# A change to a kernel

A Trainium2 kernel in Tile. Each change is traced through the code before it is run; then its result is given, and at the end why.

## The inputs

From the reference program:

~~~python
kernel_name = 'mk_conv_preact_d4_conv_nhwc128_a823c6'
~~~

The reference program's inputs, by name, type and shape:

~~~text
x: float32 [4, 56, 56, 128]
L0_conv_wq: float32 [128, 128]
L0_conv_bq: float32 [128]
L0_conv_wk: float32 [128, 128]
L0_conv_bk: float32 [128]
L0_conv_wv: float32 [128, 128]
L0_conv_bv: float32 [128]
L0_conv_wo: float32 [128, 128]
L0_conv_bo: float32 [128]
L0_conv_w1: float32 [128, 512]
L0_conv_b1: float32 [512]
L0_conv_w2: float32 [512, 128]
L0_conv_b2: float32 [128]
L0_conv_g1: float32 [128]
L0_conv_be1: float32 [128]
L0_conv_g2: float32 [128]
L0_conv_be2: float32 [128]
L1_conv_w_in: float32 [128, 512]
L1_conv_conv_w: float32 [3, 3, 1, 256]
L1_conv_conv_b: float32 [256]
L1_conv_w_xproj: float32 [256, 40]
L1_conv_w_dt: float32 [8, 256]
L1_conv_b_dt: float32 [256]
L1_conv_A_log: float32 [256, 16]
L1_conv_D_param: float32 [256]
L1_conv_ln_w: float32 [256]
L1_conv_ln_b: float32 [256]
L1_conv_w_out: float32 [256, 128]
L2_conv_kernel: float32 [3, 3, 128, 128]
L2_conv_bias: float32 [128]
L2_conv_offset_w: float32 [3, 3, 128, 18]
L2_conv_offset_b: float32 [18]
L3_conv_wq: float32 [128, 128]
L3_conv_bq: float32 [128]
L3_conv_wk: float32 [128, 128]
L3_conv_bk: float32 [128]
L3_conv_wv: float32 [128, 128]
L3_conv_bv: float32 [128]
L3_conv_wo: float32 [128, 128]
L3_conv_bo: float32 [128]
L3_conv_w1: float32 [128, 512]
L3_conv_b1: float32 [512]
L3_conv_w2: float32 [512, 128]
L3_conv_b2: float32 [128]
L3_conv_g1: float32 [128]
L3_conv_be1: float32 [128]
L3_conv_g2: float32 [128]
L3_conv_be2: float32 [128]
~~~

## The kernel

This version passes the check below. Parts that the changes do not touch are left out, as marked.

~~~python
import math
from contextlib import ExitStack
import numpy as np
import concourse.bass as bass
import concourse.tile as tile
from concourse import mybir
from concourse._compat import with_exitstack
F32 = mybir.dt.float32
F32R = mybir.dt.float32r
I32 = mybir.dt.int32
AF = mybir.ActivationFunctionType
ALU = mybir.AluOpType
AX = mybir.AxisListType
PSUM = bass.MemoryType.PSUM
DRAM = bass.MemoryType.DRAM
P = 128
HW = 56
L = HW * HW
CH = 448
NCK = L // CH
NH = 4
DK = P // NH
SCALE = 1.0 / math.sqrt(DK)
WS = 7
SHIFT = 3
NWIN = HW // WS
# ... lines 27 to 31 left out
QB = 112
NTB = L // QB
LP = NKB * KB
MW = 512
KW = L // MW * MW
NST = 16
SC = 224
TB = 28
# ... lines 40 to 44 left out
NX = DTR + 2 * NST
KK = 9
TR = HW + 2
def _swin_cols():
    return [("wq", 128), ("wk", 128), ("wv", 128), ("wo", 128),
            ("w1", 512), ("w2", 512), ("b1", 4), ("bq", 1), ("bk", 1),
            ("bv", 1), ("bo", 1), ("b2", 1), ("g1", 1), ("be1", 1), ("g2", 1), ("be2", 1)]
COLS = {
    "C": [("ident", 128), ("gmat", 128), ("center1", 128), ("center2", 128), ("others2", 128), ("ones1", 1), ("ones2", 1), ("lo", 1), ("dmask", TB), ("halves", HW), ("base", 2 * KK * NTB)],
    "L0": _swin_cols(),
    "L1": [("w_in", 512), ("w_xproj", 2 * NX), ("w_out", 256), ("conv_w", 18), ("conv_b", 2), ("b_dt", 2),
           ("A_log", 2 * NST), ("D", 2), ("ln_w", 2), ("ln_b", 2), ("w_dt", 256)],
    "L2": [("kernel", KK * 128), ("offset_w", KK * 18), ("bias", 1), ("offset_b", 1)],
    "L3": _swin_cols(),
}
def _offsets(cols):
    at, n = {}, 0
    for name, w in cols:
        at[name] = (n, w)
        n += w
    return at, n
class _Net:
    def __init__(self, ctx, tc, x, packs, out):
        self.tc, self.nc, self.x_in, self.out = tc, tc.nc, x, out
        self.B = x.shape[0]
        nc = self.nc
        wp = ctx.enter_context(tc.tile_pool(name="weights", bufs=1))
        self.keep = wp
        self.w = {}
        for i, (layer, cols) in enumerate(COLS.items()):
            at, n = _offsets(cols)
            t = wp.tile([P, n], F32, tag=f"w_{layer}", name=f"w_{layer}")
            (nc.sync if i % 2 == 0 else nc.scalar).dma_start(t, packs[layer])
            self.w[layer] = {name: t[:, o : o + k] for name, (o, k) in at.items()}
        c = self.w["C"]
        self.ident, self.gmat = c["ident"], c["gmat"]
        self.ones = {1: c["ones1"], 2: c["ones2"]}
        self.center = {1: (c["center1"],), 2: (c["center2"], c["others2"])}
        self.sel = wp.tile([P, KB], F32R, tag="sel", name="sel")
        nc.vector.memset(self.sel.bitcast(F32), 0.0)
        for h in range(NH):
            nc.vector.memset(self.sel[h * DK : h * DK + 2, :].bitcast(F32), 1.0)
        self.ident2 = wp.tile([64 + NX, NX], F32R, tag="ident2", name="ident2")
        nc.vector.memset(self.ident2.bitcast(F32), 0.0)
        for k in (0, 64):
            nc.vector.tensor_copy(self.ident2[k : k + NX, :], self.ident[:NX, :NX])
        self.one32 = wp.tile([P, DK], F32, tag="one32", name="one32")
        nc.vector.memset(self.one32, 1.0)
# ... lines 93 to 104 stand in the diff
        nc.tensor.matmul(pm[:, 0:1], lhsT=self.gmat, rhs=mv[:, 0:1], start=True, stop=True)
        mean = sb.tile([P, 1], F32, tag="gn_mean", name="gn_mean")
        nc.vector.tensor_copy(mean, pm[:, 0:1])
        dv = sb.tile([P, 1], F32, tag="gn_dv", name="gn_dv")
        nc.vector.tensor_sub(dv, mv[:, 0:1], mean)
        nc.vector.scalar_tensor_tensor(dv, dv, dv, mv[:, 1:2], ALU.mult, ALU.add)
        pv = ps.tile([P, 512], F32, tag="mm", name="gn_pv")
        nc.tensor.matmul(pv[:, 0:1], lhsT=self.gmat, rhs=dv, start=True, stop=True)
        rstd = sb.tile([P, 1], F32, tag="gn_rstd", name="gn_rstd")
        nc.scalar.activation(rstd, pv[:, 0:1], AF.Sqrt, bias=self.eps)
        nc.vector.reciprocal(rstd, rstd)
        return mean, rstd
    def gn_apply(self, out, x, gn):
        self.nc.vector.tensor_scalar(out, x, gn[0], gn[1], ALU.subtract, ALU.mult)
    def ln_center(self, xs, bank):
        n, wd = len(xs), xs[0].shape[-1]
        pcs = []
        for j in range(n):
            pcs.append(bank("ln_pc"))
            for i in range(n):
                self.nc.tensor.matmul(pcs[j][:, :wd], lhsT=self.center[n][i != j], rhs=xs[i], start=(i == 0), stop=(i == n - 1))
        return pcs
    def ln_spread(self, sq, bank, sb):
        nc, n, k = self.nc, sq.shape[1], sq.shape[2] // QB
        pv = bank("ln_pv")
        for i in range(k):
            for j in range(n):
                nc.tensor.matmul(pv[:QB, i : i + 1], lhsT=sq[:, j, i * QB : (i + 1) * QB], rhs=self.ones[n][:, 0:1], start=(j == 0), stop=(j == n - 1))
        rs = sb.tile([QB, k], F32, tag="ln_rs", name="ln_rs")
        nc.scalar.activation(rs, pv[:QB, :k], AF.Sqrt, bias=self.eps[:QB])
        nc.vector.reciprocal(rs, rs)
        return rs
    def ln_rows(self, dst, rs, bank):
        nc, k = self.nc, rs.shape[1]
        pb = bank("ln_pb")
# ... lines 140 to 156 stand in the diff
        with self.tc.tile_pool(name=f"prep_{layer}", bufs=1, space=PSUM) as ps:
            p = ps.tile([P, 512], F32, tag="mm", name="prep")
            nc.tensor.matmul(p[:, 0:1], lhsT=w["wo"], rhs=w["bv"], start=True, stop=True)
            nc.vector.tensor_add(boe, p[:, 0:1], w["bo"])
        w["boe"] = boe
    def window_pieces(self, wi):
        r0 = wi * WS + SHIFT
        cut = min(WS, HW - r0)
        rows = [(0, cut, r0)] + ([(cut, WS, 0)] if cut < WS else [])
        cc = HW - ((NWIN - 1) * WS + SHIFT)
        cols = [(0, NWIN - 1, 0, WS, SHIFT), (NWIN - 1, NWIN, 0, cc, HW - cc), (NWIN - 1, NWIN, cc, WS, 0)]
        for ra, rb, y in rows:
            for wa, wb, ca, cb, xx in cols:
                yield (slice(wa, wb), slice(ra, rb), slice(ca, cb)), (y, y + rb - ra, xx, (wb - wa) * (cb - ca), cb - ca)
# ... lines 171 to 173 left out
    def windows(self, layer, x, x1, gn, sb, bank):
        nc, w = self.nc, self.w[layer]
        img = x.rearrange("p (h w) -> p h w", w=HW)
        img1 = x1.rearrange("p (h w) -> p h w", w=HW)
        n1, ng = WS * WS, NPR * NH
        order = [(wi + 3) % NWIN for wi in range(NWIN)]
        tile_of = lambda name, shape: [sb.tile([P] + shape, F32, tag=f"{name}{i}", name=f"{name}{i}", bufs=1) for i in range(2)]
        xw, qp = tile_of("xw", [NWIN, 64]), tile_of("qp", [NPR, 3, 64])
        kb, pz = tile_of("kb", [NWIN, NH, n1]), tile_of("pz", [ng, 2, 64])
        later = {}
        def keep(name, t, shape):
            later[name, t] = sb.tile([P] + shape, F32, tag=name, name=name)
            return later[name, t]
        def tokens(t):
# ... lines 188 to 190 left out
            for (a, r, c), at in self.window_pieces(order[t]):
                (nc.vector if t < 2 else nc.gpsimd).tensor_scalar(xv[:, a, r, c], self.piece(img, at), gn[0], gn[1], ALU.subtract, ALU.mult)
            if t < 2:
                for z in (qp, kb, pz):
# ... lines 195 to 199 left out
        def queries(t):
            pq = later.pop(("q", t))[:, :BAND].rearrange("p (r j k) -> p r j k", j=2, k=n1)
            for j in range(2):
                nc.scalar.activation(qp[t % 2][:, :, 2 * j, :n1], pq[:, :, j, :], AF.Identity, bias=w["bq"])
        def keys(t):
            pk = later.pop(("k", t))[:, :BAND].rearrange("p (w k) -> p w k", k=n1)
            for h in range(NH):
                rows = slice(h * DK, (h + 1) * DK)
                nc.scalar.activation(kb[t % 2][rows, :, h, :], pk[rows], AF.Identity, bias=w["bk"][rows])
# ... lines 209 to 238 left out
        def turn(t):
            for r in range(NPR):
                pt = later["pt", t, r] = bank("pt")
                for h in range(NH):
                    nc.tensor.transpose(pt[:, h * P : (h + 1) * P], pz[t % 2][:, r * NH + h].rearrange("q j k -> q (j k)"), self.ident)
        def turned(t):
            at = keep("at", t, [NPR, NH * P])
            for r in range(NPR):
                nc.scalar.copy(at[:, r], later.pop(("pt", t, r)))
        def weigh(t):
            at, v = later.pop(("at", t)), later.pop(("v", t))
            po = bank("pwo")
            for r in range(NPR):
                for h in range(NH):
                    rows = slice(h * DK, (h + 1) * DK)
                    nc.tensor.matmul(po[rows, r * P : (r + 1) * P], lhsT=v[:, r * P + h * DK : r * P + (h + 1) * DK], rhs=at[:, r, h * P : (h + 1) * P], start=True, stop=True)
            nc.vector.tensor_copy(keep("o", t, [NWIN, n1]), po.rearrange("p (w k) -> p w k", k=64)[:, :, :n1])
        def out(t):
            py = bank("pwy")
            nc.tensor.matmul(py[:, :BAND], lhsT=w["wo"], rhs=later.pop(("o", t)).rearrange("p w k -> p (w k)"), start=True, stop=True)
            pyw = py[:, :BAND].rearrange("p (w r c) -> p w r c", r=WS, c=WS)
            for (a, r, c), at in self.window_pieces(order[t]):
                nc.scalar.activation(self.piece(img1, at), pyw[:, a, r, c], AF.Identity, bias=w["boe"])
        return dict(tokens=tokens, project=project, queries=queries, keys=keys, values=values, scores=scores,
                    exponentials=exponentials, normalize=normalize, turn=turn, turned=turned, weigh=weigh, out=out)
    def attention(self, layer, x, x1, oT, sb):
        nc, tc, w = self.nc, self.tc, self.w[layer]
        ks = sb.tile([P, LP], F32, tag="ks", name="ks")
        qs = sb.tile([P, LP], F32, tag="qs", name="qs")
        nm = sb.tile([P, L], F32R, tag="nm", name="nm")
        va = sb.tile([P, NKB, P], F32, tag="va", name="va")
        kl = sb.tile([P, NH, L - KW], F32, tag="kl", name="kl")
        nc.gpsimd.memset(ks[:, L:], 0.0)
        nc.gpsimd.memset(qs[:, L:], 0.0)
        def part(c):
            return slice(c * CH, (c + 1) * CH)
        def head(h):
            return slice(h * DK, (h + 1) * DK)
        blocks = [slice(q, min(L, q + P)) for q in range(0, L, P)]
        early = 4
        xn = oT
        with tc.manual_schedule():
            def maxima_of(i, tb):
                return tb.tile([P, NH, NCK], F32, tag="mx", name="mx", bufs=6)
            def maximum(i, h, kc, mx, bank, keys):
                q = blocks[i]
                n, m = q.stop - q.start, keys.stop - keys.start
                pm = bank("pm")
                nc.tensor.matmul(pm[:, :m], lhsT=qs[head(h), q.start : q.start + P], rhs=ks[head(h), keys], start=True, stop=True)
                nc.vector.tensor_reduce(mx[:n, h, kc : kc + 1], pm[:n, :m], AX.X, ALU.max)
            def maxima_out(i, mx, bank, tb):
                q = blocks[i]
                n = q.stop - q.start
                ng = tb.tile([P, NH], F32, tag="ng", name="ng")
                nc.vector.tensor_reduce(ng[:n], mx[:n], AX.X, ALU.max, negate=True)
                yield
                n4 = tb.tile([P, NH, DK], F32, tag="n4", name="n4")
                nc.scalar.copy(n4[:n], ng[:n, :, None].to_broadcast([n, NH, DK]))
                yield
                pt = bank("pmt")
                nc.tensor.transpose(pt[:, :n], n4[:n].rearrange("q h d -> q (h d)"), self.ident[:n, :n])
                hi = tb.tile([P, P], F32R, tag="hi", name="hi")
                nc.scalar.copy(hi[:, :n], pt[:, :n])
                nc.vector.scalar_tensor_tensor(nm[:, q], hi[:, :n].bitcast(F32), self.w["C"]["lo"], pt[:, :n], ALU.mult, ALU.add)
# ... lines 303 to 309 stand in the diff
                    (pc,) = self.ln_center([x1[:, part((c + 3) % NCK)]], bank)
                    sq = tb.tile([P, 2, CH], F32, tag="ln_sq", name="ln_sq")
                    nc.scalar.activation(sq[:, 0, :], pc[:, :CH], AF.Square)
                    ln[c] = pc, sq
                def spread(c):
                    ln[c] += (self.ln_spread(ln[c][1][:, 0:1, :], bank, tb),)
                def scale(c):
                    pc, sq, rs = ln[c]
                    self.ln_rows(sq[:, 1, :], rs, bank)
                    nc.vector.tensor_mul(sq[:, 0, :], pc[:, :CH], sq[:, 1, :])
                def shift(c):
                    nc.scalar.activation(xn[:, part(c)], ln.pop(c)[1][:, 0, :], AF.Identity, bias=w["be1"], scale=w["g1"])
                def inputs(c):
                    for n, dst in (("k", ks), ("q", qs)):
                        pq = bank("ap" + n)
                        nc.tensor.matmul(pq[:, :CH], lhsT=w["w" + n], rhs=xn[:, part(c)], start=True, stop=True)
                        nc.scalar.activation(dst[:, part(c)], pq[:, :CH], AF.Identity, bias=w["b" + n])
                    pv = bank("apv")
                    new = [k for k in range(NKB) if part(c).start < min(L, (k + 1) * KB) <= part(c).stop]
                    for i, k in enumerate(new):
                        nk = min(KB, L - k * KB)
                        nc.tensor.matmul(pv[:nk, i * P : (i + 1) * P], lhsT=xn[:, k * KB : k * KB + nk], rhs=w["wv"], start=True, stop=True)
                    n = len([k for k in new if (k + 1) * KB <= L])
                    nc.scalar.copy(va[:, new[0] : new[0] + n, :].rearrange("k b c -> k (b c)"), pv[:, : n * P])
                    if n < len(new):
                        nc.scalar.copy(va[: L - new[-1] * KB, new[-1], :], pv[: L - new[-1] * KB, n * P : (n + 1) * P])
                    there = lambda i: min(L, blocks[i].stop) <= part(c).stop
                    groups.extend((i, kc) for i in range(early) for kc in range(c + 1) if there(i) and (kc == c or blocks[i].stop > part(c).start))
                mx0 = [maxima_of(i, tb) for i in range(early)]
                groups = []
                def some():
                    if groups:
                        i, kc = groups.pop(0)
                        for h in range(NH):
                            maximum(i, h, kc, mx0[i], bank, part(kc))
                def do(name, t):
                    if name in of_windows:
                        if 0 <= t < NWIN:
                            of_windows[name](t)
                    elif 0 <= t < NCK:
                        {"center": center, "spread": spread, "scale": scale, "shift": shift, "inputs": inputs}[name](t)
                for name in ("tokens", "project", "queries", "keys", "values"):
                    do(name, 0)
                do("tokens", 1)
                for u in range(NWIN + 1):
                    if u != 1:
                        do("scores", u)
                    do("out", u - 1)
                    some()
                    do("tokens", u + 2)
                    if u != 1:
                        do("exponentials", u)
                    do("center", u - 2)
                    if u != 1:
                        do("normalize", u)
                    do("project", u + 1)
                    do("spread", u - 2)
                    do("queries", u + 1)
                    do("values", u + 1)
# ... lines 369 to 390 left out
            with tc.tile_pool(name="at_sb", bufs=2) as tb, tc.tile_pool(name="at_ps", bufs=2, space=PSUM) as ps:
                bank = lambda name: ps.tile([P, 512], F32, tag="mm", name=name, bufs=7)
                todo = [[(i, kc) for i in range(early, len(blocks)) for kc in range(L // MW)] for h in range(NH)]
                total_m = sum(map(len, todo))
                mxs, left, outs, late, steps, lasts = {}, {}, [], [], [], []
# ... lines 396 to 413 left out
                def last_keys():
                    while lasts:
# ... lines 416 to 418 left out
                        pm = bank("pl")
# ... lines 420 to 460 left out
                def values(g):
# ... lines 462 to 464 left out
                    if k == 0:
                        m["po"] = ps.tile([P, 512], F32, tag="po", name="po", bufs=1)
                    src = lambda h: es[g, h // 2][:, h % 2, :]
                    for h in range(NH):
                        nc.tensor.matmul(m["po"][head(h), :CH], lhsT=va[:nk, k, head(h)], rhs=src(h)[:nk], start=(k == 0), stop=(k == NKB - 1))
                    if k in by_ones(qc):
                        pd = bank("pd")
                        ones(nk, src, pd)
                        if k == by_ones(qc)[0]:
                            m["rest"] = tb.tile([P, CH], F32, tag="rest", name="rest")
# ... lines 475 to 477 left out
                    for p in range(2):
                        es.pop((g - 1, p), None)
                    if k == NKB - 1:
                        m["ou"] = tb.tile([P, CH], F32, tag="ou", name="ou", bufs=1)
                        nc.scalar.copy(m["ou"], m["po"][:, :CH])
# ... lines 483 to 486 left out
                def invert(qc, i):
                    r = made[qc]["rest"][:, i * QB : (i + 1) * QB]
                    nc.vector.reciprocal(r, r)
                def normalize(qc):
                    m = made.pop(qc)
                    nc.gpsimd.tensor_mul(oT[:, part(qc)], m["ou"], m["rest"])
                ng = NCK * NKB
                for g in range(ng + 8):
                    qc, k = divmod(g, NKB)
                    if g < ng and k == 0 and qc >= 1:
                        while outs:
# ... lines 498 to 514 left out
                        values(g - 1)
                    if qc >= 1 and k == 4:
                        total(qc - 1)
                    if qc >= 1 and k == 7:
                        normalize(qc - 1)
                assert not made and not outs and not any(todo)
    def swin(self, layer, x, last=None):
        nc, tc, w = self.nc, self.tc, self.w[layer]
        with tc.tile_pool(name="sw1", bufs=1) as s1:
            x1 = s1.tile([P, L], F32, tag="x1", name="x1")
# ... lines 525 to 554 stand in the diff
        nc.scalar.activation(self.A, w["A_log"], AF.Exp)
        nc.vector.tensor_scalar_mul(self.A, self.A, -1.0)
        self.D4 = self.keep.tile([P, 2], F32, tag="D4", name="D4")
        nc.vector.tensor_scalar_mul(self.D4, w["D"], 4.0)
        self.xd_d = [self.dpool.tile([NX, L], F32, tag=f"xd{b}", name=f"xd_d{b}") for b in range(self.B)]
        self.dl_d = [self.dpool.tile([P, 2, L], F32, tag=f"dl{b}", name=f"dl_d{b}") for b in range(self.B)]
    def mamba(self, b, x):
        nc, tc, w = self.nc, self.tc, self.w["L1"]
        with tc.tile_pool(name="mb", bufs=1) as s1:
            xa = s1.tile([P, 2, L], F32, tag="xa", name="xa")
            gn = self.mamba_conv(b, x, xa, s1)
            ya = s1.tile([P, 2, L], F32, tag="big", name="ya")
            for j in range(2):
                nc.vector.tensor_scalar_mul(ya[:, j, :], xa[:, j, :], self.D4[:, j : j + 1])
            self.mamba_scan(b, xa, ya, s1)
            self.mamba_out(x, ya, gn)
    def mamba_conv(self, b, x, xa, s1):
        nc, tc, w = self.nc, self.tc, self.w["L1"]
        xp = s1.tile([P, 2, TR, TR], F32, tag="big", name="xp")
        nc.gpsimd.memset(xp, 0.0)
        with tc.tile_pool(name="mc", bufs=2) as sb, tc.tile_pool(name="mc_ps", bufs=2, space=PSUM) as ps:
# ... lines 576 to 582 stand in the diff
                for j in range(2):
                    pi = ps.tile([P, 512], F32, tag="mm", name="pi")
                    nc.tensor.matmul(pi[:, :CH], lhsT=w["w_in"][:, j * P : (j + 1) * P], rhs=xg, start=True, stop=True)
                    dst = xp[:, j, 1 + 8 * c : 9 + 8 * c, 1 : 1 + HW]
                    src = pi[:, :CH].rearrange("p (h w) -> p h w", w=HW)
                    if j == 0:
                        nc.scalar.copy(dst, src)
                    else:
                        nc.vector.tensor_copy(dst, src)
            def steps(c):
                cols = slice(c * CH, (c + 1) * CH)
                px = ps.tile([P, 512], F32, tag="xd", name="px", bufs=1)
                for j in range(2):
                    nc.tensor.matmul(px[:NX, :CH], lhsT=w["w_xproj"][:, j * NX : (j + 1) * NX], rhs=xa[:, j, cols], start=(j == 0), stop=(j == 1))
                xd = sb.tile([NX, CH], F32, tag="xd", name="xd")
                nc.scalar.copy(xd, px[:NX, :CH])
                nc.sync.dma_start(self.xd_d[b][:, cols], xd)
                pd = ps.tile([P, 2, 512], F32, tag="dt", name="pd", bufs=1)
                for j in range(2):
                    nc.tensor.matmul(pd[:, j, :CH], lhsT=w["w_dt"][:DTR, j * P : (j + 1) * P], rhs=xd[:DTR, :], start=True, stop=True)
                nc.sync.dma_start(self.dl_d[b][:, :, cols], self.softplus(pd[:, :, :CH], w["b_dt"], sb))
            for c in range(NCK):
                for j in range(2):
                    pc = ps.tile([P, 512], F32, tag="cv", name="pc")
                    for k in range(KK):
                        ky, kx = k // 3, k % 3
                        nc.tensor.matmul(
                            pc[:, :CH].rearrange("p (h w) -> p h w", w=HW),
# ... lines 611 to 615 left out
                    nc.scalar.activation(xa[:, j, c * CH : (c + 1) * CH], pc[:, :CH], AF.Silu, bias=w["conv_b"][:, j : j + 1])
                steps(c)
        return gn
# ... lines 619 to 625 left out
    def mamba_scan(self, b, xa, ya, s1):
# ... lines 627 to 629 left out
        with tc.tile_pool(name="ms", bufs=2) as sb, tc.tile_pool(name="ms_ps", bufs=2, space=PSUM) as ps, tc.manual_schedule():
            carry = sb.tile([P, 2, 4, NST, 2], F32, tag="carry", name="carry", bufs=1)
            nc.vector.memset(carry, 0.0)
            x2 = sb.tile([64 + NX, SC], F32R, tag="x2", name="x2", bufs=1)
            nc.gpsimd.memset(x2.bitcast(F32), 0.0)
# ... lines 635 to 637 left out
            def bank(name):
                return ps.tile([P, 512], F32, tag="mm", name=name)
            def chunk(c):
# ... lines 641 to 649 left out
                def high():
                    m["xs"] = sb.tile([NX, SC // TB, 4, TB], F32, tag="xs", name="xs", bufs=1)
# ... lines 652 to 656 left out
                    nc.gpsimd.tensor_tensor(m["xs"][:, :, 1, :], split(m["xd"]), split(m["xh"].bitcast(F32)), ALU.subtract)
# ... lines 658 to 783 left out
            def add_up(u):
# ... lines 785 to 793 left out
                if e == 1:
                    pairs.pop(q)
            def sum_out(q):
                backs[q] = sb.tile([YR, 2, P], F32, tag="ys", name="ys", bufs=6)
                nc.scalar.copy(backs[q].rearrange("r e c -> r (e c)"), sums.pop(q)[:YR, : 2 * P])
            def back(g):
                pb = made[g]["pb"] = bank("pyb")
                for r in range(2):
                    for d in range(4):
                        t = backs[4 * g + 2 * r + d // 2]
                        nc.tensor.matmul(pb[:, (2 * d + r) * HW : (2 * d + r + 1) * HW], lhsT=t[:, d % 2, :], rhs=halves, start=True, stop=True)
            def back_add(g, d):
                pb = made[g]["pb"][:, 2 * d * HW : (2 * d + 2) * HW].rearrange("p (r t) -> p r t", t=HW)
                yv = self.direction(ya[:, g % 2, :], d, 2 * (g // 2), 2)
                nc.vector.tensor_tensor(yv, yv, pb, ALU.add)
# ... lines 809 to 817 left out
            for u in range(-32, nu + 9):
# ... lines 819 to 822 left out
                for f in soon.pop(u, ()):
# ... lines 824 to 836 left out
                for f in plan.pop(u, ()):
                    f()
            assert not plan and not soon
    def softplus(self, pd, b, sb):
        nc, n = self.nc, pd.shape[-1]
        dl = sb.tile([P, 2, n], F32, tag="dl", name="dl")
        e = sb.tile([P, 2, n], F32, tag="sp_e", name="sp_e")
        u = sb.tile([P, 2, n], F32, tag="sp_u", name="sp_u")
        for j in range(2):
            nc.vector.tensor_scalar(dl[:, j, :], pd[:, j, :], b[:, j : j + 1], None, ALU.add)
        nc.vector.scalar_tensor_tensor(e, dl, -1.0, dl, ALU.mult, ALU.max)
        nc.scalar.activation(e, e, AF.Exp, scale=-1.0)
        nc.vector.tensor_scalar_add(u, e, 1.0)
        nc.vector.scalar_tensor_tensor(e, u, -1.0, e, ALU.add, ALU.subtract)
        nc.scalar.activation(u, u, AF.Ln)
        nc.vector.tensor_sub(u, u, e)
        nc.vector.scalar_tensor_tensor(dl, dl, 0.0, u, ALU.max, ALU.add)
# ... lines 854 to 878 stand in the diff
        z = self.keep.tile([116, 4 * P], F32, tag="z", name="zero")
        nc.vector.memset(z, 0.0)
        for t in self.tables:
            nc.sync.dma_start(
                t.rearrange("(a b) c -> a b c", a=116), z[:, None, :].to_broadcast([116, TR * TR // 116, 4 * P])
            )
    def deform(self, b, x):
        nc, tc, w = self.nc, self.tc, self.w["L2"]
        tab = self.tables[b]
        n2 = NTB * KK
        with tc.tile_pool(name="df", bufs=1) as s1:
            idx = s1.tile([QB, n2], I32, tag="idx", name="idx")
            wt = s1.tile([QB, n2, 4], F32, tag="wt", name="wt")
# ... lines 892 to 898 stand in the diff
                gt = sb.tile([QB, NTB, P], F32, tag="gt", name="gt")
                for t in range(0, NTB, 4):
                    pt = ps.tile([P, 512], F32, tag="mm", name="pgt")
                    for i in range(4):
                        nc.tensor.transpose(pt[:QB, i * P : (i + 1) * P], xg[:, (t + i) * QB : (t + i + 1) * QB], self.ident)
                    nc.scalar.copy(gt[:, t : t + 4, :].rearrange("q t c -> q (t c)"), pt[:QB, :])
                tv = tab.rearrange("(t r x) (k c) -> r x t k c", r=2, x=TR, k=4)
                for k in range(4):
                    for r in range(2):
                        y = r + 1 - k // 2
                        dst = tv[y % 2, 1 - k % 2 : 1 - k % 2 + HW, y // 2 : y // 2 + NTB, k, :]
                        (nc.sync, nc.scalar)[r].dma_start(dst, gt[r * HW : (r + 1) * HW, :, :])
                of = sb.tile([18, L], F32, tag="of", name="of")
                for c in range(NCK):
                    pf = ps.tile([P, 512], F32, tag="mm", name="pf")
# ... lines 914 to 922 left out
                    nc.scalar.activation(of[:, c * CH : (c + 1) * CH], pf[:18, :CH], AF.Identity, bias=w["offset_b"][:18, :])
                pt = ps.tile([P, 512], F32, tag="mm", name="pof")
                for t in range(NTB):
                    nc.tensor.transpose(pt[:QB, t * 18 : (t + 1) * 18], of[:, t * QB : (t + 1) * QB], self.ident[:18, :18])
                pos = sb.tile([QB, 2 * n2], F32, tag="pos", name="pos")
                nc.vector.tensor_add(pos, pt[:QB, : 2 * n2], self.w["C"]["base"][:QB, :])
                nc.vector.tensor_scalar(pos, pos, -1.0, float(HW), ALU.max, ALU.min)
                fi = sb.tile([QB, 2 * n2], I32, tag="fi", name="fi")
                nc.vector.tensor_copy(fi, pos)
                fl = sb.tile([QB, 2 * n2], F32, tag="fl", name="fl")
                nc.vector.tensor_copy(fl, fi)
                up = sb.tile([QB, 2 * n2], F32, tag="up", name="up")
                nc.vector.tensor_tensor(up, fl, pos, ALU.is_gt)
                nc.vector.tensor_sub(fl, fl, up)
                fr = sb.tile([QB, 2, 2 * n2], F32, tag="fr", name="fr")
                nc.vector.tensor_sub(fr[:, 1, :], pos, fl)
                nc.vector.tensor_scalar(fr[:, 0, :], fr[:, 1, :], -1.0, 1.0, ALU.mult, ALU.add)
                fl2 = fl.rearrange("q (n s) -> q n s", s=2)
                ix = sb.tile([QB, n2], F32, tag="ix", name="ix")
                nc.vector.scalar_tensor_tensor(ix, fl2[:, :, 0], float(TR), fl2[:, :, 1], ALU.mult, ALU.add)
# ... lines 943 to 947 left out
            with tc.tile_pool(name="dg", bufs=2) as sb, tc.tile_pool(name="dg_ps", bufs=2, space=PSUM) as ps:
                for c in range(NCK):
                    vt = sb.tile([P, KK, CH], F32, tag="vt", name="vt")
                    for i in range(CH // QB):
                        t = c * (CH // QB) + i
                        g = sb.tile([QB, KK, 4, P], F32, tag="g", name="g", bufs=4)
# ... lines 954 to 962 left out
                        nc.vector.tensor_tensor(gf, gf, wv[:, :, None].to_broadcast([QB, KK * 4, P]), ALU.mult)
                        nc.vector.tensor_add(g[:, :, 0:2, :], g[:, :, 0:2, :], g[:, :, 2:4, :])
                        val = sb.tile([QB, KK, P], F32, tag="val", name="val")
                        nc.vector.tensor_add(val, g[:, :, 0, :], g[:, :, 1, :])
                        for k in range(0, KK, 3):
                            pt = ps.tile([P, 3, QB], F32, tag="tr", name="pvt", bufs=3)
                            for m in range(3):
                                nc.tensor.transpose(pt[:, m, :], val[:, k + m, :], self.ident[:QB, :QB])
                            nc.scalar.copy(vt[:, k : k + 3, i * QB : (i + 1) * QB], pt)
                    po = ps.tile([P, 512], F32, tag="y", name="pdo")
                    for k in range(KK):
# ... lines 974 to 979 stand in the diff
            self.nc.sync.dma_start(x[:, cols], self.x_in[b + 1][:, cols])
    def run(self):
        x = self.x
        self.nc.sync.dma_start(x, self.x_in[0])
        self.swin_prepare("L0")
        self.swin_prepare("L3")
# ... lines 986 to 991 stand in the diff
            self.swin("L3", x, last=b)
@with_exitstack
def kernel_body(ctx: ExitStack, tc: tile.TileContext, x, packs, out):
    _Net(ctx, tc, x, packs, out).run()
def _constants():
    ident = np.eye(P, dtype=np.float32)
    gmat = np.kron(np.eye(32), np.full((4, 4), 0.25)).astype(np.float32)
    q = np.arange(P)
    lo = -(q % 2).astype(np.float32)[:, None]
# ... lines 1001 to 1009 left out
    return {"ident": ident, "gmat": gmat, "ones1": np.full((P, 1), 1.0 / P, np.float32),
            "ones2": np.full((P, 1), 0.5 / P, np.float32), "center1": (ident - 1.0 / P).astype(np.float32),
            "center2": (ident - 0.5 / P).astype(np.float32), "others2": np.full((P, P), -0.5 / P, np.float32), "lo": lo, "dmask": dmask, "halves": halves, "base": base.reshape(P, -1)}
def _swin_pack(g):
    by_part = lambda a: np.ascontiguousarray(a.reshape(-1, P).T)
    d = {n: g(n) for n in ("wq", "wk", "wv", "wo", "w1")}
    d["w2"] = g("w2").reshape(4, P, P).transpose(1, 0, 2).reshape(P, -1)
    for n in ("b1", "bq", "bk", "bv", "bo", "b2", "g1", "be1", "g2", "be2"):
        d[n] = by_part(g(n))
    return d
def _mamba_pack(g):
    halves = lambda a: a.reshape((2, P) + a.shape[1:]).swapaxes(0, 1).reshape(P, -1)
    d = {"w_in": g("w_in"), "w_xproj": halves(g("w_xproj")), "w_out": halves(g("w_out")), "A_log": halves(g("A_log"))}
    d["conv_w"] = halves(np.ascontiguousarray(g("conv_w").reshape(KK, 2 * P).T))
    for n in ("conv_b", "b_dt", "ln_w", "ln_b"):
# ... lines 1025 to 1028 left out
def _deform_pack(g):
    return {"kernel": g("kernel").reshape(KK, P, P).transpose(1, 0, 2).reshape(P, -1),
            "offset_w": g("offset_w").reshape(KK, P, 18).transpose(1, 0, 2).reshape(P, -1),
            "bias": g("bias").reshape(P, 1), "offset_b": g("offset_b").reshape(18, 1)}
def _packs(inputs):
    def getter(layer):
        return lambda n: np.ascontiguousarray(inputs[f"{layer}_conv_{n}"])
# ... lines 1036 to 1038 left out
    for layer, cols in COLS.items():
        at, n = _offsets(cols)
        a = np.zeros((P, n), np.float32)
        for name, (o, w) in at.items():
            v = parts[layer][name]
            assert v.shape[1] == w, (layer, name, v.shape)
            a[: v.shape[0], o : o + w] = v
        out[layer] = a
    return out
def kernel(**inputs):
# ... lines 1049 to 1051 left out
    B = x.shape[0]
# ... lines 1053 to 1063 left out
~~~

## The check

Each version is built for the chip and then run in the instruction-level simulator with its race detector on. The run must end, and the outputs must be finite and agree with the reference within bounds. A version can fail by a data race, a semaphore race, a deadlock, NaN or inf, wrong values, a read of memory that it has not written, or a refusal by the build. The simulator fills memory that was never written with NaN and refuses most reads of bytes that still belong to an earlier tile. Tile gives a tile its slot at its first write; tiles of one tag take their slots in the order in which the code first writes them, while other ready work may be reordered; a deadlock over slots is found when the kernel is built.

## Change 1, to the kernel above

~~~diff
--- before.py
+++ after.py
@@ -93,12 +93,13 @@
         self.eps = wp.tile([P, 1], F32, tag="eps", name="eps")
         nc.vector.memset(self.eps, 1e-5)
         self.x = wp.tile([P, L], F32, tag="x", name="x")
+        self.st = wp.tile([P, NCK, 6], F32, tag="gn_st", name="gn_st")
         self.dpool = ctx.enter_context(tc.tile_pool(name="tables", bufs=1, space=DRAM))
-    def group_norm(self, x, sb, ps):
+    def stats(self, x, c):
+        self.nc.vector.bn_stats(self.st[:, c, :], x[:, c * CH : (c + 1) * CH])
+    def group_norm(self, sb, ps):
         nc = self.nc
-        st = sb.tile([P, NCK, 6], F32, tag="gn_st", name="gn_st")
-        for c in range(NCK):
-            nc.vector.bn_stats(st[:, c, :], x[:, c * CH : (c + 1) * CH])
+        st = self.st
         mv = sb.tile([P, 2], F32, tag="gn_mv", name="gn_mv")
         nc.vector.bn_aggr(mv, st.rearrange("p c s -> p (c s)"))
         pm = ps.tile([P, 512], F32, tag="mm", name="gn_pm")
@@ -140,17 +141,6 @@
         for i in range(k):
             nc.tensor.matmul(pb[:, i * QB : (i + 1) * QB], lhsT=rs[:, i : i + 1].to_broadcast([QB, P]), rhs=self.ident[:QB, :QB], start=True, stop=True)
         nc.scalar.copy(dst, pb[:, : k * QB])
-    def layer_norm(self, outs, xs, gb, sb, bank):
-        nc, n, wd = self.nc, len(xs), xs[0].shape[-1]
-        pcs = self.ln_center(xs, bank)
-        sq = sb.tile([P, n, wd], F32, tag="ln_sq", name="ln_sq")
-        for j in range(n):
-            nc.scalar.activation(sq[:, j, :], pcs[j][:, :wd], AF.Square)
-        rb = sb.tile([P, wd], F32, tag="ln_rb", name="ln_rb")
-        self.ln_rows(rb, self.ln_spread(sq, bank, sb), bank)
-        for j in range(n):
-            nc.vector.tensor_mul(sq[:, j, :], pcs[j][:, :wd], rb)
-            nc.scalar.activation(outs[j], sq[:, j, :], AF.Identity, bias=gb[1][:, j : j + 1], scale=gb[0][:, j : j + 1])
     def swin_prepare(self, layer):
         nc, w = self.nc, self.w[layer]
         boe = self.keep.tile([P, 1], F32, tag=f"boe_{layer}", name=f"boe_{layer}")
@@ -303,7 +293,7 @@
                 yield
             with tc.tile_pool(name="ap_sb", bufs=2) as tb, tc.tile_pool(name="ap_ps", bufs=8, space=PSUM) as ps:
                 bank = lambda name: ps.tile([P, 512], F32, tag="mm", name=name)
-                of_windows = self.windows(layer, x, x1, self.group_norm(x, tb, ps), tb, bank)
+                of_windows = self.windows(layer, x, x1, self.group_norm(tb, ps), tb, bank)
                 nc.gpsimd.memset(kl, 0.0)
                 ln = {}
                 def center(c):
@@ -525,30 +515,68 @@
             oT = s1.tile([P, L], F32, tag="oT", name="oTi")
             with tc.tile_pool(name="sw2", bufs=1) as s2:
                 self.attention(layer, x, x1, oT, s2)
-            with tc.tile_pool(name="mlp", bufs=2) as sb, tc.tile_pool(name="mlp_ps", bufs=6, space=PSUM) as ps:
-                x2 = x1
-                xn = sb.tile([P, L], F32, tag="xn2", name="xn2", bufs=1)
-                for c in range(NCK):
-                    cols = slice(c * CH, (c + 1) * CH)
-                    turned = (c - 3) % NCK
-                    py = ps.tile([P, 512], F32, tag="mm", name="py2")
-                    nc.tensor.matmul(py[:, :CH], lhsT=w["wo"], rhs=oT[:, turned * CH : (turned + 1) * CH], start=True, stop=True)
-                    nc.vector.scalar_tensor_tensor(x2[:, cols], py[:, :CH], w["boe"], x1[:, cols], ALU.add, ALU.add)
-                    self.layer_norm([xn[:, cols]], [x2[:, cols]], (w["g2"], w["be2"]), sb, lambda name: ps.tile([P, 512], F32, tag="mm", name=name))
-                    nc.gpsimd.tensor_add(x2[:, cols], x2[:, cols], x[:, cols])
-                for c in range(NCK):
-                    cols = slice(c * CH, (c + 1) * CH)
-                    h = sb.tile([P, 4, CH], F32, tag="h", name="h")
-                    for f in range(4):
-                        ph = ps.tile([P, 512], F32, tag="mm", name="ph")
-                        nc.tensor.matmul(ph[:, :CH], lhsT=w["w1"][:, f * P : (f + 1) * P], rhs=xn[:, cols], start=True, stop=True)
-                        nc.scalar.activation(h[:, f, :], ph[:, :CH], AF.Gelu, bias=w["b1"][:, f : f + 1])
-                    py = ps.tile([P, 512], F32, tag="y", name="py3", bufs=2)
-                    for f in range(4):
-                        nc.tensor.matmul(py[:, :CH], lhsT=w["w2"][:, f * P : (f + 1) * P], rhs=h[:, f, :], start=(f == 0), stop=(f == 3))
-                    nc.vector.scalar_tensor_tensor(x[:, cols], py[:, :CH], w["b2"], x2[:, cols], ALU.add, ALU.add)
-                    if last is not None:
-                        self.finish(last, x, cols)
+            self.mlp(layer, x, x1, oT, last)
+    def mlp(self, layer, x, x1, oT, last):
+        nc, tc, w = self.nc, self.tc, self.w[layer]
+        with tc.tile_pool(name="mlp", bufs=2) as sb, tc.tile_pool(name="mlp_ps", bufs=8, space=PSUM) as ps, tc.manual_schedule():
+            bank = lambda name: ps.tile([P, 512], F32, tag="mm", name=name)
+            x2, m = x1, {}
+            def cols(n):
+                c = (n + 3) % NCK
+                return slice(c * CH, (c + 1) * CH)
+            def residual(n):
+                py = bank("py2")
+                nc.tensor.matmul(py[:, :CH], lhsT=w["wo"], rhs=oT[:, n * CH : (n + 1) * CH], start=True, stop=True)
+                nc.vector.scalar_tensor_tensor(x2[:, cols(n)], py[:, :CH], w["boe"], x1[:, cols(n)], ALU.add, ALU.add)
+            def center(n):
+                (m["pc", n],) = self.ln_center([x2[:, cols(n)]], bank)
+                m["sq", n] = sb.tile([P, 2, CH], F32, tag="ln_sq", name="ln_sq")
+                nc.scalar.activation(m["sq", n][:, 0, :], m["pc", n][:, :CH], AF.Square)
+                nc.gpsimd.tensor_add(x2[:, cols(n)], x2[:, cols(n)], x[:, cols(n)])
+            def spread(n):
+                m["rs", n] = self.ln_spread(m["sq", n][:, 0:1, :], bank, sb)
+            def scale(n):
+                sq = m["sq", n]
+                self.ln_rows(sq[:, 1, :], m.pop(("rs", n)), bank)
+                nc.vector.tensor_mul(sq[:, 0, :], m.pop(("pc", n))[:, :CH], sq[:, 1, :])
+            def shift(n):
+                m["xn", n] = sb.tile([P, CH], F32, tag="xn2", name="xn2")
+                nc.scalar.activation(m["xn", n], m.pop(("sq", n))[:, 0, :], AF.Identity, bias=w["be2"], scale=w["g2"])
+            def hidden(n, fs):
+                for f in fs:
+                    if f == 0:
+                        m["h", n] = sb.tile([P, 4, CH], F32, tag="h", name="h")
+                    ph = bank("ph")
+                    nc.tensor.matmul(ph[:, :CH], lhsT=w["w1"][:, f * P : (f + 1) * P], rhs=m["xn", n], start=True, stop=True)
+                    nc.scalar.activation(m["h", n][:, f, :], ph[:, :CH], AF.Gelu, bias=w["b1"][:, f : f + 1])
+            def result(n):
+                h = m.pop(("h", n))
+                py = bank("py3")
+                for f in range(4):
+                    nc.tensor.matmul(py[:, :CH], lhsT=w["w2"][:, f * P : (f + 1) * P], rhs=h[:, f, :], start=(f == 0), stop=(f == 3))
+                m["py", n] = py
+            def store(n):
+                nc.vector.scalar_tensor_tensor(x[:, cols(n)], m.pop(("py", n))[:, :CH], w["b2"], x2[:, cols(n)], ALU.add, ALU.add)
+                if last is not None:
+                    self.finish(last, x, cols(n))
+                else:
+                    self.stats(x, (n + 3) % NCK)
+            def do(f, n, *args):
+                if 0 <= n < NCK:
+                    f(n, *args)
+            residual(0)
+            for n in range(-1, NCK):
+                do(center, n + 1)
+                do(hidden, n, (0, 1))
+                if n < 0:
+                    residual(1)
+                do(spread, n + 1)
+                do(hidden, n, (2, 3))
+                do(residual, n + 2 if n >= 0 else -1)
+                do(scale, n + 1)
+                do(result, n)
+                do(shift, n + 1)
+                do(store, n)
     def mamba_prepare(self):
         nc, w = self.nc, self.w["L1"]
         self.A = self.keep.tile([P, 2 * NST], F32, tag="A", name="A")
@@ -576,7 +604,7 @@
             dg = sb.tile([P, 18, P], F32, tag="dg", name="dg", bufs=1)
             for i in range(18):
                 nc.vector.tensor_scalar_mul(dg[:, i, :], self.ident, w["conv_w"][:, i : i + 1])
-            gn = self.group_norm(x, s1, ps)
+            gn = self.group_norm(s1, ps)
             for c in range(NCK):
                 xg = sb.tile([P, CH], F32, tag="xg", name="xg")
                 self.gn_apply(xg, x[:, c * CH : (c + 1) * CH], gn)
@@ -854,25 +882,58 @@
         return dl
     def mamba_out(self, x, ya, gn):
         nc, tc, w = self.nc, self.tc, self.w["L1"]
-        with tc.tile_pool(name="mo", bufs=2) as sb, tc.tile_pool(name="mo_ps", bufs=6, space=PSUM) as ps:
-            z = sb.tile([P, 2, L], F32, tag="z", name="z", bufs=1)
+        with tc.tile_pool(name="mo", bufs=2) as sb, tc.tile_pool(name="mo_ps", bufs=8, space=PSUM) as ps, tc.manual_schedule():
+            bank = lambda name: ps.tile([P, 512], F32, tag="mm", name=name)
+            part = lambda c: slice(c * CH, (c + 1) * CH)
+            m = {}
+            def mean(c):
+                pm = bank("pm")
+                for j in range(2):
+                    nc.tensor.matmul(pm[:, :CH], lhsT=self.center[2][1], rhs=ya[:, j, part(c)], start=(j == 0), stop=(j == 1))
+                xc = m["xc", c] = sb.tile([P, 2, CH], F32, tag="xc", name="xc")
+                sq = m["sq", c] = sb.tile([P, 2, CH], F32, tag="sq", name="sq")
+                for j in range(2):
+                    nc.vector.tensor_add(xc[:, j, :], pm[:, :CH], ya[:, j, part(c)])
+                for j in range(2):
+                    nc.scalar.activation(sq[:, j, :], xc[:, j, :], AF.Square)
+            def gate(c):
+                xg = sb.tile([P, CH], F32, tag="xg", name="xg2")
+                self.gn_apply(xg, x[:, part(c)], gn)
+                z = m["z", c] = sb.tile([P, 2, CH], F32, tag="z", name="z", bufs=3)
+                for j in range(2):
+                    pz = bank("pz")
+                    nc.tensor.matmul(pz[:, :CH], lhsT=w["w_in"][:, (2 + j) * P : (3 + j) * P], rhs=xg, start=True, stop=True)
+                    nc.scalar.activation(z[:, j, :], pz[:, :CH], AF.Silu)
+            def spread(c):
+                m["rs", c] = self.ln_spread(m.pop(("sq", c)), bank, sb)
+            def scale(c):
+                xc, rs = m["xc", c], m.pop(("rs", c))
+                pb = bank("ln_pb")
+                for i in range(CH // QB):
+                    nc.tensor.matmul(pb[:, i * QB : (i + 1) * QB], lhsT=rs[:, i : i + 1].to_broadcast([QB, P]), rhs=self.ident[:QB, :QB], start=True, stop=True)
+                for j in range(2):
+                    nc.vector.tensor_mul(xc[:, j, :], pb[:, :CH], xc[:, j, :])
+                for j in range(2):
+                    nc.scalar.activation(xc[:, j, :], xc[:, j, :], AF.Identity, bias=w["ln_b"][:, j : j + 1], scale=w["ln_w"][:, j : j + 1])
+                nc.vector.tensor_mul(xc, xc, m.pop(("z", c)))
+            def out(c):
+                xc = m.pop(("xc", c))
+                po = bank("pmo")
+                for j in range(2):
+                    nc.tensor.matmul(po[:, :CH], lhsT=w["w_out"][:, j * P : (j + 1) * P], rhs=xc[:, j, :], start=(j == 0), stop=(j == 1))
+                nc.vector.tensor_add(x[:, part(c)], x[:, part(c)], po[:, :CH])
+                self.stats(x, c)
+            mean(0)
+            gate(0)
             for c in range(NCK):
-                cols = slice(c * CH, (c + 1) * CH)
-                xg = sb.tile([P, CH], F32, tag="xg", name="xg2")
-                self.gn_apply(xg, x[:, cols], gn)
-                for j in range(2):
-                    pz = ps.tile([P, 512], F32, tag="mm", name="pz")
-                    nc.tensor.matmul(pz[:, :CH], lhsT=w["w_in"][:, (2 + j) * P : (3 + j) * P], rhs=xg, start=True, stop=True)
-                    nc.scalar.activation(z[:, j, cols], pz[:, :CH], AF.Silu)
-            for c in range(NCK):
-                cols = slice(c * CH, (c + 1) * CH)
-                yn = sb.tile([P, 2, CH], F32, tag="yn", name="yn")
-                self.layer_norm([yn[:, j, :] for j in range(2)], [ya[:, j, cols] for j in range(2)], (w["ln_w"], w["ln_b"]), sb, lambda name: ps.tile([P, 512], F32, tag="mm", name=name))
-                nc.vector.tensor_mul(yn, yn, z[:, :, cols])
-                po = ps.tile([P, 512], F32, tag="y", name="pmo", bufs=2)
-                for j in range(2):
-                    nc.tensor.matmul(po[:, :CH], lhsT=w["w_out"][:, j * P : (j + 1) * P], rhs=yn[:, j, :], start=(j == 0), stop=(j == 1))
-                nc.vector.tensor_add(x[:, cols], x[:, cols], po[:, :CH])
+                spread(c)
+                if c + 1 < NCK:
+                    mean(c + 1)
+                    gate(c + 1)
+                if c >= 1:
+                    out(c - 1)
+                scale(c)
+            out(NCK - 1)
     def deform_prepare(self):
         nc, tc = self.nc, self.tc
         self.tables = [self.dpool.tile([TR * TR, 4 * P], F32, tag=f"tab{b}", name=f"tab{b}") for b in range(self.B)]
@@ -892,7 +953,7 @@
             with tc.tile_pool(name="dc", bufs=1) as sb, tc.tile_pool(name="dc_ps", bufs=2, space=PSUM) as ps:
                 gp = sb.tile([P, TR, TR], F32, tag="gp", name="gp")
                 nc.gpsimd.memset(gp, 0.0)
-                gn = self.group_norm(x, sb, ps)
+                gn = self.group_norm(sb, ps)
                 self.gn_apply(gp[:, 1 : 1 + HW, 1 : 1 + HW], x.rearrange("p (h w) -> p h w", w=HW), gn)
                 xg = sb.tile([P, L], F32, tag="xg", name="xgd")
                 self.gn_apply(xg, x, gn)
@@ -974,6 +1035,7 @@
                         nc.tensor.matmul(po[:, :CH], lhsT=w["kernel"][:, k * P : (k + 1) * P], rhs=vt[:, k, :], start=(k == 0), stop=(k == KK - 1))
                     cols = slice(c * CH, (c + 1) * CH)
                     nc.vector.scalar_tensor_tensor(x[:, cols], po[:, :CH], w["bias"], x[:, cols], ALU.add, ALU.add)
+                    self.stats(x, c)
     def finish(self, b, x, cols):
         self.nc.sync.dma_start(self.out[b][:, cols], x[:, cols])
         if b + 1 < self.B:
@@ -986,6 +1048,8 @@
         self.mamba_prepare()
         self.deform_prepare()
         for b in range(self.B):
+            for c in range(NCK):
+                self.stats(x, c)
             self.swin("L0", x)
             self.mamba(b, x)
             self.deform(b, x)
~~~

### Trace

1. The diff, in order.
 - `__init__` and `group_norm`: one persistent `self.st` [P, 7, 6] F32 in pool "weights". A new `stats(x, c)` writes one chunk of it, and `group_norm` only aggregates.
 - `layer_norm` is removed; its two callers are rewritten.
 - Attention, `mamba_conv` and `deform` call `group_norm` without x.
 - The MLP becomes `mlp`, a software pipeline under `tc.manual_schedule()`, with one PSUM tag "mm" of 8 banks and SBUF tags ln_sq, ln_rs, xn2 and h at 2 slots each.
 - `mamba_out` becomes a pipeline under `tc.manual_schedule()`: PSUM "mm" of 8; SBUF xg, xc, sq and ln_rs at 2; z at 3.
 - `deform` calls `self.stats(x, c)` after each chunk. `run` calls `stats` for all chunks at the top of each image.

2. Who writes `self.st` before each read? For image b, `run` writes chunks 0..6 and `swin("L0")` aggregates. `mlp` with `last=None` writes `(n + 3) % NCK` for n = 0..6, that is 3,4,5,6,0,1,2, so all seven, after each x write; `mamba_conv` reads those. `mamba_out` writes c = 0..6 for `deform`, and `deform` writes 0..6 for L3. With `last=b` the `mlp` skips stats and `finish` reloads x, after which `run` recomputes them. Every aggregate follows seven fresh writes, and `gn` lives in its own mean and rstd tiles. The chain is complete.

3. Legality and space. `bn_stats` takes 448 elements into 6 columns, as the old line did. The lasting tile holds 7*6*4 = 168 bytes per partition, with one less such tile in the pools that held it. The new mlp pool drops a 12544-byte xn and the mo pool drops a 25088-byte z, so both shrink. The attention total cannot be formed from the printed lines.

4. Indices in `mlp`: old c uses oT chunk (c-3)%7; new n uses oT chunk n and x chunk (n+3)%7, the same pairing. `residual(0)` comes first, `residual(1)` inside n = -1, then n = 0 gives `residual(2)`, up to n = 4 giving 6; n = 5 and 6 fall outside the guard. Each `center(n+1)` therefore follows its residual.

5. Do the 8 PSUM slots of `mlp` suffice? At n = 0 the first writes are pc(1), ph, ph, ln_pv, ph, ph, py2, ln_pb: eight tiles. pc(1) is last read by `tensor_mul` in `scale(1)`. The ninth tile, py3, comes after it in the code, so it can take pc's slot. py3 is read by `store(0)` before the next pc is written. At n = 6 only ph tiles and py3 remain. For SBUF, ln_sq(n+1) runs from center to shift inside one trip; xn2(n+1) is written in `shift`, after the last reader of xn2(n) in `hidden`; h ends at `result`. No cycle here.

6. Data order in `mlp`: `center` adds x into x2 on gpsimd after the centring matmul has read x2, and `store` overwrites x later; all are Tile accesses whose dependencies are tracked. GpSimd operands are x2 and x in SBUF, so the PSUM ban in the Trainium skill's page "PSUM — Partial Sum Buffer" is not touched.

7. Arithmetic in `mamba_out`: center[2][1] is others2, -0.5/128 everywhere, so pm is minus the mean over 256 channels and `pm + ya` is the centred value. `ln_spread` gets [P, 2, 448], so n = 2 and k = 4, using ones2. `tensor_mul(xc, pb, xc)` has one PSUM input and `tensor_add(xc, pm, ya)` one, as VectorE permits. The values are sound.

8. PSUM in `mamba_out`: pm, pz, pz, ln_pv, pmo and ln_pb are each consumed inside their own function, so eight banks are ample. sq(c) ends in `spread(c)`, before `mean(c+1)` writes sq(c+1): two slots hold. z(c) ends in `scale(c)`: three slots are more than enough.

9. How many xc tiles are live? Quoted: `xc = m["xc", c] = sb.tile([P, 2, CH], F32, tag="xc", name="xc")` in a pool of `bufs=2`, with no bufs of its own. The last reader is in `out(c)`: `rhs=xc[:, j, :]`.
 - Prologue: `mean(0)` writes xc(0) in slot 0.
 - c = 0: spread(0), mean(1) writes xc(1) in slot 1, gate(1), no out, scale(0) rewrites xc(0).
 - c = 1: spread(1), then `mean(2)`, which first writes xc(2). Slot 0 still belongs to xc(0), whose reader `out(0)` stands after `mean(2)` and `gate(2)` in the same trip. Slot 1 belongs to xc(1), needed by scale(1) and out(1), later still.
 A third slot would be needed, and only two exist.

10. Can `out(0)` overtake? Its inputs, xc(0) after scale(0) and w_out, are ready, so the question is queue order. Under `tc.manual_schedule()` the code's order stands on each engine. VectorE reaches the `tensor_add` of `mean(2)` and waits for xc(0)'s release. Behind it on VectorE is `gn_apply` of gate(2), which makes xg(2). TensorE has done pm(2) and next meets the pz matmul of gate(2), which needs xg(2). The po matmuls of out(0) sit behind that one. The Trainium skill's page "TensorE: Matmul & The Clock Gate" says MATMULs stay in program order and only weight loads are pulled ahead, while VectorE is strict FIFO. So VectorE waits for out(0) on TensorE, TensorE waits for xg(2) on VectorE, and the cycle closes.

11. Would it disappear if ready work could be moved? A scheduler free to reorder could run gn_apply(2), then pz(2), then out(0) before the `tensor_add` of mean(2): xg(2) has a slot from xg(0), and z(2) has a third slot. That escape depends on reordering inside the manual region; the printed lines do not show what that call allows, but the code's careful interleaving there only makes sense if written order is kept.

12. Remaining places: `deform` writes stats right after its x chunk on VectorE, with a tracked dependency. `run` puts stats after the DMA of x. Neither yields a fault.

13. Weighing: data, indices, PSUM slots and the statistics chain hold. One fault remains, the two-slot xc tag with three overlapping lifetimes at c = 1. It depends on no timing and would be found when slots are assigned at build. The forecast is a deadlock over slots, with reordering in the manual region as the only way out.

Verdict before the run: it deadlocks (chance of passing: 9 in 100).

### Result

The version deadlocked.

~~~text
DeadlockException: Deadlock detected!
Tile xc_22229 (needed by I-22231, InstTensorTensor from kernel.py::896) is waiting for a slot of tag 'xc' (without tag= or offset=, a tile's tag is its name) of pool 'mo' (bufs=2); all of that tag's slots are held by xc_22159, xc_22189.
If the tiles on a line above must be live at the same time, raise bufs= for their tag or give some of them another tag.
  line 1123, in kernel: with tile.TileContext(nc) as tc:
~~~

## Trying a fix

Step 9 found this fault. The message's `xc_22159` and `xc_22189` are xc(0) and xc(1), which hold both slots of pool 'mo', and `xc_22229` is xc(2) in `mean(2)`. A repair can supply a third slot; that keeps the written interleaving.

~~~diff
--- before.py
+++ after.py
@@ -891,5 +891,5 @@
                 for j in range(2):
                     nc.tensor.matmul(pm[:, :CH], lhsT=self.center[2][1], rhs=ya[:, j, part(c)], start=(j == 0), stop=(j == 1))
-                xc = m["xc", c] = sb.tile([P, 2, CH], F32, tag="xc", name="xc")
+                xc = m["xc", c] = sb.tile([P, 2, CH], F32, tag="xc", name="xc", bufs=3)
                 sq = m["sq", c] = sb.tile([P, 2, CH], F32, tag="sq", name="sq")
                 for j in range(2):
~~~

With three slots, `mean(c + 1)` takes the slot of xc(c-2), whose `out(c - 2)` stands in the previous trip, so no wait points forward. The tag grows by 2*448*4 = 3584 bytes per partition, less than the removed 25088-byte z leaves free. The tags sq, ln_rs, xg and z, the eight banks, and the tags of `mlp` end their lifetimes in time. A value or race fault hidden by the failed build is the remaining risk, and a small one. Chance of passing: 91 in 100.

The patched version passed the check.

The pass confirms that three slots let the loop be built in its written order, and that no second fault lay behind this one for the check; the patched version was not run on a chip. The patch cures the fault for the check. A third slot was not the only possible repair: with `out(c - 1)` before `mean(c + 1)` two slots would hold the tiles of `xc`, but the written interleaving would change. The patch gives up 3584 bytes per partition and no part of the pipeline. The printed lines show no other tag that needs the same mend.

## Why change 1 failed

A tile takes its slot at its first write, as the stated check says, and a tag has only `bufs` slots, as the message shows. When more tiles than slots lie between first write and last reader in the written order, the next first write must wait for a reader written after it. That wait deadlocks when the reader in turn depends on the waiting write, through data or through the order kept on each engine, as in step 10. Before the change, `yn` was written and last read within one trip, and no `tc.manual_schedule()` stood around the loop, so two slots were enough.

On a chip. The build stops while the instructions are being ordered, so no program exists and nothing reaches a chip.

The trace in hindsight. The forecast was right, by the real cause. Step 9 decided it, with three overlapping lifetimes on two slots, and step 10 traced the wait around the two queues.

These counts of the trace hold: eight "mm" tiles come before py3 in step 5, step 3 has 168, 12544 and 25088 bytes, and k = 448/112 = 4 in step 7.

Step 11 left open whether ready work could move inside `tc.manual_schedule()` and rested on a guess about that call; the result shows that no such escape took place. The pass of the patched version, which differs only in `bufs=3`, supports steps 2 to 8 and 12, whose lines are the same there. The trace named no second fault.

To carry over. When a loop is rewritten as a software pipeline under a manual schedule, count for each tag, in the written order, how many tiles have been first written before the oldest one's last reader, and compare that with the tag's `bufs`. Where the count is larger, check whether the reader that would free the slot can run while the new tile's first write waits; if it stands behind that write, directly or through another engine, the build deadlocks.
